# A change to a kernel

A Trainium2 kernel in raw Bass. Each change is traced through the code before it is run; then its result is given, and at the end why.

## The inputs

From the reference program:

~~~python
kernel_name = 'mk_vit_tower_cls_d1_tok_img256_r4_ca5121'
~~~

The reference program's inputs, by name, type and shape:

~~~text
x: float32 [128, 64, 64, 3]
cls_tok: float32 [1, 1, 64]
L0_tok_fc0_w: float32 [3, 32]
L0_tok_fc0_b: float32 [32]
L0_tok_sw0: float32 [32, 32, 20, 20]
L0_tok_cw0: float32 [32, 32]
L0_tok_cb0: float32 [32]
L0_tok_sw1: float32 [32, 32, 20, 20]
L0_tok_cw1: float32 [32, 32]
L0_tok_cb1: float32 [32]
L0_tok_sw2: float32 [32, 32, 20, 20]
L0_tok_cw2: float32 [32, 32]
L0_tok_cb2: float32 [32]
L0_tok_sw3: float32 [32, 32, 20, 20]
L0_tok_cw3: float32 [32, 32]
L0_tok_cb3: float32 [32]
L0_tok_fc1_w: float32 [32, 64]
L0_tok_fc1_b: float32 [64]
L0_tok_fc2_w: float32 [64, 1]
L0_tok_fc2_b: float32 [1]
L0_attn_in_w: float32 [64, 64]
L0_attn_in_b: float32 [64]
L0_attn_ln_g: float32 [64]
L0_attn_ln_b: float32 [64]
L0_attn_inproj_w: float32 [256, 64]
L0_attn_conv_w: float32 [128, 4]
L0_attn_conv_b: float32 [128]
L0_attn_xproj_w: float32 [48, 128]
L0_attn_dtproj_w: float32 [128, 16]
L0_attn_dtproj_b: float32 [128]
L0_attn_A_log: float32 [128, 16]
L0_attn_Dp: float32 [128]
L0_attn_outproj_w: float32 [64, 128]
L0_attn_out_w: float32 [64, 64]
L0_attn_out_b: float32 [64]
L0_attn_oln_g: float32 [64]
L0_attn_oln_b: float32 [64]
L0_ffn_gate_w: float32 [64, 16]
L0_ffn_gate_b: float32 [16]
L0_ffn_w1: float32 [16, 64, 128]
L0_ffn_b1: float32 [16, 128]
L0_ffn_w2: float32 [16, 128, 64]
L0_ffn_b2: float32 [16, 64]
L0_ffn_gamma: float32 [64]
L0_ffn_beta: float32 [64]
~~~

## The kernel

This version passes the check below. Parts that the changes do not touch are left out, as marked.

~~~python
import numpy as np
from contextlib import ExitStack
import concourse.bass as bass
from concourse import mybir
F32 = mybir.dt.float32
ACT = mybir.ActivationFunctionType
ALU = mybir.AluOpType
P = 128
B, H, W, CH, CIN = 128, 64, 64, 32, 3
M = 20
KR = 2 * M
CHUNK = 16
GI = 4
NG = CHUNK // GI
NCHUNK = B // CHUNK
LAYERS = 4
NB = 8
BC = 512
# ... lines 19 to 60 left out
def fno_program(nc, t, nchunk=NCHUNK):
    ctx = ExitStack()
    with ctx:
        def sb(name, shape):
            return ctx.enter_context(nc.sbuf_tensor(name, shape, F32))
        def sem(name):
            return ctx.enter_context(nc.semaphore(name))
# ... lines 68 to 84 left out
        S = sb("S", [P, 2, KG, CHUNK, HALF])
# ... lines 86 to 94 left out
        ev = [ctx.enter_context(nc.psum_tensor(f"ev{i}", [P, BC], F32)) for i in range(4)]
# ... lines 96 to 194 left out
        def _(sp):
            sp.nop().then_inc(stored, 16)
            def load_coords(chunk, g):
                rows = t["coords"][bass.ds(chunk * NG + g, 1), :, :].rearrange("a p n -> (a p) n")
# ... lines 199 to 208 left out
            with nc.allow_non_contiguous_dma(reason="small weights, once"):
                for dst, src in first_sp:
                    sp.dma_start(dst, src).then_inc(first_in, 16)
                load_coords(0, 1)
                sp.wait_ge(dve_cleared, len(zeroed_dve))
                for dst, src in once:
                    sp.dma_start(dst, src).then_inc(mixw_in, 16)
            sp.wait_ge(cleared, 2 + len(zeroed_pool))
            load_mix(0)
            def chunk_loads(chunk, more, last_coords=None):
# ... lines 219 to 233 left out
                for g in range(NG):
                    sp.wait_ge(rows_ready, chunk * NG + g + 2)
                    rows = t["maps"][bass.ds(chunk * NG + g, 1), :, :].rearrange("a p n -> (a p n)")
                    rows = rows.rearrange("(b a i q n w) -> a n i q b w", b=2, a=2, i=NB, q=4, n=2)
# ... lines 238 to 250 left out
        def _(pe):
            pe.nop().then_inc(g1_used, 1)
            pe.wait_ge(first_in, N_FIRST)
            def run(kind, chunk, ev0, ga0, layer):
# ... lines 255 to 313 left out
                def turn_d(g):
                    for i in range(TURN_D):
                        shared = g == 0 and i % 2
                        ps = ga_tile() if shared else ev_tile()
                        for s in range(4):
# ... lines 319 to 321 left out
                            rows = S[:, r, kg, b0:b0 + 2, :].rearrange("p b k -> p (b k)")
# ... lines 323 to 422 left out
                def last_group(g, v_at, fc2_before):
# ... lines 424 to 462 left out
                    at = n["ev"] + (2 if more else 0)
                    pe.wait_ge(ev_taken, ev0 + at - N_EV + 2)
# ... lines 465 to 521 left out
        def _(dve):
# ... lines 523 to 534 left out
            def run(kind, chunk, ev0, ga0, layer):
# ... lines 536 to 541 left out
                def take(dst, src):
                    dve.tensor_copy(dst, src).then_inc(ev_taken, 1)
# ... lines 544 to 576 left out
                def turn_x(g, part=range(0, TURN_X, 2)):
                    for i in part:
                        if kind != "last":
                            dve.wait_ge(xt_ready, xt_done(kind, chunk, layer) + NB * g + 2 * (i // 2) + 2)
                        take(x_X[:, g, BC * i:BC * i + BC], ev_tile()[:, :])
# ... lines 582 to 590 left out
                def maps(g):
                    dve.tensor_scalar(rows_out[:, g, :], ev_tile()[:, :], fc2_bias[:, :], None, ALU.add)\
# ... lines 593 to 629 left out
        def _(act):
            act.wait_ge(cleared, 2)
            with nc.allow_non_contiguous_dma(reason="small weights, once"):
                for dst, src in first_act:
                    act.dma_start(dst, src).then_inc(first_in, 16)
            act.nop().then_inc(ga_taken, 1)
            def run(kind, chunk, ev0, ga0, layer):
                n = 0
                def inverse_h():
                    m = n
                    for i in range(1, INV_T, 2):
                        act.wait_ge(ga_ready, ga0 + m + 1)
                        act.activation(V[0:HALF + KR, :, 4 * i:4 * i + 4],
                                       ga[m % N_GA][0:HALF + KR, :].rearrange("p (c n) -> p n c", n=P), ACT.Copy)\
# ... lines 644 to 646 left out
                if kind != "first":
                    for kg, k0 in [(1, 0), (1, MIX_K), (KG - 1, 0), (3, 0), (3, MIX_K)]:
# ... lines 649 to 653 left out
                        act.activation(s[:, 1, :, :, 1], z[:, :, :, 0], ACT.Copy, scale=-1.0)
                        act.activation(s[:, 1, :, :, 0], z[:, :, :, 1], ACT.Copy)
                        act.activation(s[:, 0], z, ACT.Copy).then_inc(ga_taken, 1)
                        n += 1
                    for i in range(1, TURN_D, 2):
                        act.wait_ge(ga_ready, ga0 + n + 1)
                        k0 = HALF * (4 * i // (2 * KG)) + J * (4 * i % (2 * KG))
                        act.activation(D[:, :, k0:k0 + 16], ga[n % N_GA][:, :].rearrange("p (k c) -> p c k", c=CH),
                                       ACT.Copy).then_inc(ga_taken, 1)
                        n += 1
                    n = inverse_h()
                for g in range(NG):
                    for i in range(NB):
                        act.wait_ge(ga_ready, ga0 + n - i + 2 * (i // 2) + 2)
                        f = ACT.Copy if kind == "first" else ACT.Gelu
                        bc, h0 = i % 2, 16 * (i // 2)
                        blocks = x_X[:, g, 2 * BC * (i // 2):2 * BC * (i // 2) + 2 * BC]
# ... lines 671 to 677 left out
                    def turn_x(i):
# ... lines 679 to 681 left out
                        act.activation(x_X[:, g, BC * i:BC * i + BC], ga[n % N_GA][:, :], ACT.Copy)\
                            .then_inc(ga_taken, 1)
                        return n + 1
                    def fc1(i):
                        for m in range(J * i, J * i + J):
# ... lines 687 to 691 left out
                            act.activation(g1[:, m % N_G1, :], ga[(n + m - J * i) % N_GA][:, :], ACT.Gelu,
                                           bias=fc1_bias[:, :]).then_inc(ga_taken, 1)
                        return n + J
                    def inverse_h_pair(i):
                        act.wait_ge(ga_ready, ga0 + n + 1)
                        act.activation(V[0:HALF + KR, HALF:P, 8 * i:8 * i + 8],
                                       ga[n % N_GA][0:HALF + KR, :].rearrange("p (c n) -> p n c", n=HALF), ACT.Copy)\
# ... lines 699 to 710 left out
DM, DI, DS, DTR, DC, WS = 64, 128, 16, 16, 4, 32
SEQ = H + 1
BLK = 2048
HB = BLK // 2
# ... lines 715 to 717 left out
NE, FF = 16, 128
# ... lines 719 to 721 left out
def token_program(nc, t):
    ctx = ExitStack()
    with ctx:
        def sb(name, shape, dt=F32):
            return ctx.enter_context(nc.sbuf_tensor(name, shape, dt))
        padded = []
        table = {}
        def sem(name, per_block=0):
            table[name] = (ctx.enter_context(nc.semaphore(name)), per_block)
            return name
        loads = []
        def load(name, shape, src):
            tile = sb(name, shape)
            loads.append((tile, src, tile))
            return tile
        def twice(name, cols, src):
            tile = sb(name, [P, cols])
            for hf in range(2):
                loads.append((tile[DM * hf:DM * hf + DM, :], src, tile))
            return tile
        def diagonal(name, rows, cols, src):
            tile = sb(name, [2 * rows, 2 * cols])
            padded.append(tile[:, :])
            for hf in range(2):
                loads.append((tile[rows * hf:rows * hf + rows, cols * hf:cols * hf + cols], src, tile))
            return tile
        def column(name, n, src):
            return load(name, [n, 1], src.rearrange("(p a) -> p a", a=1))
        def columns(name, src):
            return twice(name, 1, src.rearrange("(p a) -> p a", a=1))
        ident = load("t_ident", [P, P], t["dft"][:, 3 * DFT_N + 2 * P:3 * DFT_N + 3 * P])
        center = diagonal("center", DM, DM, t["center"])
        average = diagonal("average", DM, 1, t["average"][:, 0:1])
        iota = load("iota", [P, NE], t["iota"])
        cls = twice("cls", 1, t["cls"])
        in_w = diagonal("in_wt", DM, DM, t["in_w"])
        in_b = columns("in_b", t["in_b"])
        ln_g, ln_b = columns("ln_g", t["ln_g"]), columns("ln_b", t["ln_b"])
        inproj = twice("inproj", 2 * DI, t["inproj"])
# ... lines 761 to 770 stand in the diff
        Dp = column("Dp", DI, t["Dp"])
        outproj = load("outproj", [DI, DM], t["outproj"])
        out_w = diagonal("out_wt", DM, DM, t["out_w"])
        out_b = columns("out_b", t["out_b"])
        oln_g, oln_b = columns("oln_g", t["oln_g"]), columns("oln_b", t["oln_b"])
        gate_w = diagonal("gate_w", DM, NE, t["gate_w"])
        gate_b = sb("gate_b", [P, NE])
        w1 = twice("w1", NE * FF, t["w1"].rearrange("d e f -> d (e f)"))
        b1 = load("b1", [FF, NE], t["b1"])
# ... lines 780 to 782 left out
        eps, std_first = sb("eps", [P, 1]), sb("std_first", [P, 1])
        sel = sb("sel", [P, 32, P], BF16)
        xdt_t = sb("xdt_t", [DTR, DI])
        draw_w = sb("draw_w", [DI, DI])
        NT = HB // P
        raw = sb("raw", [P, NT, P])
        h0, res, nrm, xn, h1, out_t = [sb(n, [P, HB]) for n in ("h0", "res", "nrm", "xn", "h1", "out_t")]
        last_tok = sb("last_tok", [P, B // 2])
        sq = sb("sq", [P, HB])
        cen = sb("cen", [P, HB])
# ... lines 793 to 800 stand in the diff
        du_t = sb("du_t", [P, 2 * NT, DI])
        b_t = sb("b_t", [P, 2 * NT, DS])
        b_du = [sb(f"b_du{i}", [P, NT, DI]) for i in range(2)]
        hc = [sb(f"hc{i}", [DI, HB]) for i in range(2)]
        yz = sb("yz", [DI, BLK])
        bc_t, bc_sum = sb("bc_t", [P, 2, DS]), sb("bc_sum", [P, 2])
        logits = sb("logits", [P, 2 * NT, NE])
        top_v = sb("top_v", [P, 2 * NT, 8])
        top_i = sb("top_i", [P, 2 * NT, 8], U32)
# ... lines 810 to 813 left out
        gate_p = sb("gate_p", [P, NT, 3, 2 * NE], BF16)
        gate_r = sb("gate_r", [P, NT, 2 * NE])
        ident16 = sb("ident16", [P, P], BF16)
        hid = [sb(f"hid{i}", [FF, 2, BC]) for i in range(2)]
        hid_g = [sb(f"hid_g{i}", [FF, 2, BC]) for i in range(2)]
        psA = ctx.enter_context(nc.psum_tensor("psA", [P, BLK], F32))
        psB = ctx.enter_context(nc.psum_tensor("psB", [P, BLK], F32))
        first_tiles = {id(tile) for tile in (ident, center, average, cls, in_w, in_b, ln_g, ln_b, xproj, dtproj, A)}
        early = [(tile, src) for tile, src, of in loads if id(of) in first_tiles]
        later = [(tile, src) for tile, src, of in loads if id(of) not in first_tiles]
        N_ZERO = 1 + len(decay)
        NS_ALL = 2 * DS
        NC = HB // BC
        NM = NC * NE
        early_in, weights_in = sem("early_in"), sem("weights_in")
        zeroed, padded_ready, sel_ready = sem("zeroed"), sem("padded_ready"), sem("sel_ready")
        ident16_ready = sem("ident16_ready")
# ... lines 831 to 836 left out
        turned = sem("turned", NC)
        raw_free = sem("raw_free", NC)
        h0_ready = sem("h0_ready", NC)
        centered = sem("centered", 5 * NC)
        squared = sem("squared", 5 * NC)
        variance = sem("variance", 5 * NC)
        std_ready = sem("std_ready", 5 * NC)
        rstd_ready = sem("rstd_ready", 5 * NC)
        spread = sem("spread", 5 * NC)
        cen_ready = sem("cen_ready", 5 * NC)
        normed = sem("normed", 4 * NC)
        hin_ready = sem("hin_ready", NC)
        res_ready = sem("res_ready", NC)
        x_ready = sem("x_ready", NC)
        z_ready = sem("z_ready", 1)
        sz_ready = sem("sz_ready", 1)
# ... lines 853 to 864 stand in the diff
        du_turned, du_copied = sem("du_turned", NC), sem("du_copied", NC)
        b_scaled = sem("b_scaled", NS_ALL)
        decay_ready = sem("decay_ready", NS_ALL)
        scanned = sem("scanned", NS_ALL)
        hc_ready = sem("hc_ready", NS_ALL)
        y_added = sem("y_added", NS_ALL)
        yz_ready = sem("yz_ready", 1 + NC)
        proj_ready = sem("proj_ready", 2 * NC)
        hr_ready = sem("hr_ready", 3 * NC)
        gl_ready = sem("gl_ready", 1)
        top_ready = sem("top_ready", 1)
        ge_ready = sem("ge_ready", 1)
        gate_ready = sem("gate_ready", 1)
        gateT_ready, gate_copied = sem("gateT_ready", 1), sem("gate_copied", 1)
        gate_split, splitT_ready = sem("gate_split", 1), sem("splitT_ready", 1)
        hid_ready = sem("hid_ready", NM)
        g_ready = sem("g_ready", NM)
        relu_ready = sem("relu_ready", NM)
        gated = sem("gated", NM)
# ... lines 884 to 890 stand in the diff
                body(blk, BLK, WS)
            body(NBLK, TAIL, 1)
        def stand_alone(eng):
            eng.nop().then_inc(S_(wait_passed), 1)
        def counters(eng, blk):
            seen, before = {}, {}
            def base(per):
                if per not in before:
                    before[per] = blk * per if isinstance(blk, int) else eng.snap(blk * per)
                return before[per]
            def wait(name, k=None, unit=1):
                s, per = table[name]
                k = seen.get(name, 0) + 1 if k is None else k
                seen[name] = k
                eng.wait_ge(s, base(per * unit) + k * unit)
            wait.base = base
            return wait
        def S_(name):
            return table[name][0]
        def cut(w):
            return [(c, min(BC, w - c)) for c in range(0, w, BC)]
        def both(tile, w, c=0, n=None, rows=slice(None)):
            return tile[rows, :].rearrange("p (h n) -> p h n", h=2)[:, :, c:c + (w // 2 if n is None else n)]
        def paired(ps, c, n):
            return ps[:, 2 * c:2 * c + 2 * BC].rearrange("p (h n) -> p h n", h=2)[:, :, 0:n]
        def scans(w):
            return 2 if w == BLK else 1
        def piece(tile, w, s, rows=slice(None)):
            return tile[rows, HB * s:HB * s + HB] if w == BLK else both(tile, w, rows=rows)
# ... lines 920 to 924 left out
        def _(pool):
            for tile in padded:
                pool.memset(tile, 0.0).then_inc(S_(padded_ready), 1)
            pool.memset(eps[:, :], EPS).then_inc(S_(zeroed), 1)
# ... lines 929 to 932 left out
            pool.tensor_copy(ident16[:, :], ident[:, :]).then_inc(S_(ident16_ready), 1)
            pool.wait_ge(S_(ident16_ready), 1)
            for q in range(3):
                if q:
                    pool.wait_ge(S_(sel_ready), q)
                r = slice(32 * q, 32 * q + 32)
# ... lines 939 to 941 left out
        def _(sp):
            sp.nop().then_inc(S_(stored), 16)
            gpb = B // GI // NBLK
            def load_raw(blk):
                src = t["maps"][bass.ds(blk * gpb, gpb), :, :].rearrange("g p n -> (g p n)")
                for hf in range(2):
                    sp.dma_start(raw[:, :, DM * hf:DM * hf + DM],
                                 src.rearrange("(h j n w) -> h n j w", h=2, n=P, w=W)[hf]).then_inc(S_(maps_in), 16)
# ... lines 950 to 955 left out
            sp.wait_ge(S_(padded_ready), len(padded))
            with nc.allow_non_contiguous_dma(reason="small weights, once"):
                for dst, src in later:
                    sp.dma_start(dst[tuple(slice(None) for _ in dst.shape)], src).then_inc(S_(weights_in), 16)
                sp.dma_start(gate_b[:, :], t["gate_b"].rearrange("(a e) -> a e", a=1).to_broadcast([P, NE]))\
                    .then_inc(S_(weights_in), 16)
            with sp.Fori(0, NBLK - 1) as blk:
                sp.wait_ge(S_(raw_free), blk * NC + NC)
# ... lines 964 to 973 left out
        def _(pe):
            pe.wait_ge(S_(early_in), 16 * len(early))
            pe.transpose(psB[0:DTR, 0:DI], xproj[:, 0:DTR], ident[:, :]).then_inc(S_(xdt_turned), 1)
            pe.wait_ge(S_(xdt_ready), 1)
            pe.matmul(psB[:, BC:BC + DI], xdt_t[:, :], dtproj[:, :], start=True, stop=True).then_inc(S_(draw_w_made), 1)
            def body(blk, w, win):
                wait = counters(pe, blk)
                hw = w // 2
                nt, tp = max(hw // P, 1), min(hw, P)
                cuts = cut(hw)
                def packed(ps, lhs, rhs, c, n):
                    return pe.matmul(ps[:, c:c + n], lhs[:, :], rhs[:, c:c + n], start=True, stop=True)
                def layernorm(src, after):
                    for c, n in cuts:
                        wait(after)
                        packed(psA, center, src, c, n).then_inc(S_(centered), 1)
                    for c, n in cuts:
                        wait(squared)
                        for j in range(max(n // P, 1)):
                            last = pe.matmul(psB[0:tp, c + 2 * j:c + 2 * j + 2], sq[:, c + P * j:c + P * j + tp],
                                             average[:, :], start=True, stop=True)
                        last.then_inc(S_(variance), 1)
                    for c, n in cuts:
                        wait(rstd_ready)
                        stand_alone(pe)
                        for j in range(c // P, c // P + max(n // P, 1)):
                            for hf in range(2):
                                last = pe.matmul(psB[DM * hf:DM * hf + DM, HB + P * j:HB + P * j + tp],
                                                 rstd[0:tp, 2 * j + hf:2 * j + hf + 1].to_broadcast([tp, DM]),
                                                 ident[0:tp, 0:tp], start=True, stop=True)
                        last.then_inc(S_(spread), 1)
                if w == BLK:
# ... lines 1006 to 1008 left out
                    for j in range(NT):
                        last = pe.transpose(psA[:, P * j:P * j + P], raw[:, j, :], ident[:, :])
                        if (P * j + P) % BC == 0:
                            last.then_inc(S_(turned), 1)
                layernorm(h0, h0_ready)
                for c, n in cuts:
                    wait(normed)
                    packed(psA, in_w, nrm, c, n).then_inc(S_(hin_ready), 1)
                layernorm(res, res_ready)
                pe.wait_ge(S_(weights_in), 16 * (len(later) + 1))
                for c, n in cuts:
                    wait(normed)
                    stand_alone(pe)
                    for hf in range(2):
                        r = slice(DM * hf, DM * hf + DM)
                        at = 2 * c + BC * hf
                        last = pe.matmul(psA[:, at:at + n], inproj[r, 0:DI], nrm[r, c:c + n], start=True, stop=True)
                    last.then_inc(S_(x_ready), 1)
                for c, n in cuts:
                    for hf in range(2):
                        r = slice(DM * hf, DM * hf + DM)
                        last = pe.matmul(psB[:, HB * hf + c:HB * hf + c + n], inproj[r, DI:2 * DI], nrm[r, c:c + n],
                                         start=True, stop=True)
                last.then_inc(S_(z_ready), 1)
                rows = [(HB * hf + c + P * j, P) for c, n in cuts for hf in range(2) for j in range(BC // P)]
                if w < BLK:
                    rows = [(0, hw), (HB, hw)]
                for k, (c, n) in enumerate(cuts):
                    wait(u_ready)
                    for hf in range(2):
                        at = HB * hf + c
# ... lines 1040 to 1063 stand in the diff
                    m = len(rows) // len(cuts)
                    for j in range(m * k, m * k + m):
                        c, n = rows[j]
# ... lines 1067 to 1073 stand in the diff
                    for hf in range(2):
                        last = pe.matmul(psA[:, hw * hf:hw * hf + hw], bc_sum[0:tp, hf:hf + 1].to_broadcast([tp, DI]),
                                         ident[0:tp, 0:tp], start=True, stop=True)
                    last.then_inc(S_(bc_spread), 1)
                pe.wait_ge(S_(sel_ready), 3)
                ws = min(HB, w)
                slots = [psA[:, HB:2 * HB], psB[:, 0:HB], psB[:, HB:2 * HB]]
                for s in range(scans(w) if win > 1 else 0):
                    def spread_c(n, i):
                        for hf in range(2):
                            which = s if w == BLK else hf
                            at, m = (BC * hf, BC) if w == BLK else (hw * hf, hw)
                            c = BC * hf if w == BLK else 0
                            last = pe.matmul(slots[i % 3][:, at:at + m], sel[0:96, DS * which + n, :], parts[:, c:c + m],
                                             start=True, stop=True)
                        last.then_inc(S_(bc_ready), 1)
                    def turn_b(n, i):
                        wait(b_scaled, DS * s + n + 1)
                        stand_alone(pe)
                        for j in range(ws // P if w == BLK else 2):
                            m = P if w == BLK else hw
# ... lines 1095 to 1097 left out
                    def feed(n, which):
                        i = 2 * (DS * s + n) + which
# ... lines 1100 to 1102 left out
                    def add_y(n):
                        wait(hc_ready, DS * s + n + 1)
                        if s and n == 0:
                            wait(yz_ready, s)
                        for c, m in cut(ws):
                            last = pe.matmul(psA[:, c:c + m], ident[:, :], hc[n % 2][:, c:c + m],
                                             start=n == 0, stop=n == DS - 1)
                        last.then_inc(S_(y_added), 1)
                    for n in range(DS):
# ... lines 1112 to 1115 left out
                    add_y(DS - 1)
                for k, (c, n) in enumerate(cuts):
                    wait(yz_ready, scans(w) + k)
                    stand_alone(pe)
                    for hf in range(2):
                        last = pe.matmul(psB[DM * hf:DM * hf + DM, c:c + n], outproj[:, :],
                                         yz[:, HB * hf + c:HB * hf + c + n], start=True, stop=True)
                    last.then_inc(S_(proj_ready), 1)
                for c, n in cuts:
                    wait(hr_ready)
                    packed(psA, out_w, xn, c, n).then_inc(S_(proj_ready), 1)
                layernorm(xn, hr_ready)
                layernorm(h1, normed)
                for c, n in cuts:
                    wait(normed)
                    for j in range(c // P, c // P + max(n // P, 1)):
                        last = pe.matmul(psA[0:tp, 2 * NE * j:2 * NE * j + 2 * NE], xn[:, P * j:P * j + tp], gate_w[:, :],
                                         start=True, stop=True)
                last.then_inc(S_(gl_ready), 1)
                def first(e, c, n):
                    for hf in range(2):
                        r = slice(DM * hf, DM * hf + DM)
                        at = HB + BC * hf
                        last = pe.matmul(psA[:, at:at + n], w1[r, FF * e:FF * e + FF], xn[r, c:c + n],
                                         start=True, stop=True)
                    last.then_inc(S_(hid_ready), 1)
                def gates(i, e, c, n):
                    for hf in range(2):
                        at = HB * (i % 2) + BC * hf
                        last = pe.matmul(psB[:, at:at + n], sel[0:96, NE * hf + e, :], parts[:, c:c + n],
                                         start=True, stop=True)
                    last.then_inc(S_(g_ready), 1)
                def second(i, e, c, n):
                    wait(gated, i + 1)
                    stand_alone(pe)
                    for hf in range(2):
                        last = pe.matmul(psA[DM * hf:DM * hf + DM, c:c + n], w2[:, e, :], hid_g[i % 2][:, hf, 0:n],
# ... lines 1153 to 1158 left out
                for j in range(nt):
                    last = pe.transpose(psB[0:2 * NE, P * j:P * j + tp],
                                        gate[0:tp, 2 * j:2 * j + 2, :].rearrange("p a e -> p (a e)"), ident[0:tp, 0:tp])
                last.then_inc(S_(gateT_ready), 1)
                wait(gate_split)
                for j in range(nt):
                    last = pe.matmul(psB[0:96, HB + P * j:HB + P * j + tp],
                                     gate_p[0:tp, j, :, :].rearrange("p s a -> p (s a)"), ident16[0:tp, 0:tp],
# ... lines 1167 to 1172 left out
                for c, n in cuts:
                    packed(psA, b2, gate_t, c, n)
                wait(parts_ready)
                for i, (e, c, n) in enumerate(steps):
# ... lines 1177 to 1189 left out
        def _(act):
            act.wait_ge(S_(padded_ready), len(padded))
            with nc.allow_non_contiguous_dma(reason="small weights, once"):
                for dst, src in early:
                    act.dma_start(dst[tuple(slice(None) for _ in dst.shape)], src).then_inc(S_(early_in), 16)
            act.wait_ge(S_(early_in), 16 * len(early))
            act.wait_ge(S_(zeroed), N_ZERO)
            act.activation(A[:, :], A[:, :], ACT.Exp).then_inc(S_(a_ready), 1)
            act.wait_ge(S_(consts_ready), 1)
            def body(blk, w, win):
                wait = counters(act, blk)
                hw = w // 2
                nt, tp = max(hw // P, 1), min(hw, P)
                cuts = cut(hw)
                def sqrt_table():
                    act.activation(std_first[:, :], eps[:, :], ACT.Sqrt)
                def layernorm():
                    for c, n in cuts:
                        wait(centered)
                        act.activation(sq[:, c:c + n], psA[:, c:c + n], ACT.Square).then_inc(S_(squared), 1)
                    for c, n in cuts:
                        j, m = 2 * c // P, 2 * max(n // P, 1)
                        wait(variance)
                        act.activation(std[0:tp, j:j + m], psB[0:tp, c:c + m], ACT.Sqrt, bias=eps[0:tp, :])\
                            .then_inc(S_(std_ready), 1)
                    for c, n in cuts:
                        act.activation(cen[:, c:c + n], psA[:, c:c + n], ACT.Copy).then_inc(S_(cen_ready), 1)
                sqrt_table()
                layernorm()
                layernorm()
                wait(z_ready)
                act.activation(both(sz, w), both(psB, w), ACT.Silu).then_inc(S_(sz_ready), 1)
                for c, n in cuts:
# ... lines 1223 to 1240 stand in the diff
                    act.activation(du_t[0:tp, j, :], psA[0:tp, P * j.start:P * j.stop].rearrange("p (j d) -> p j d", d=DI),
                                   ACT.Copy).then_inc(S_(du_copied), 1)
                if win > 1:
                    wait(b_copied)
                    wait(du_copied, len(cuts))
                    stand_alone(act)
                for i in range(DS * scans(w) if win > 1 else 0):
                    s, n = i // DS, i % DS
                    if i >= 2:
                        wait(bc_ready, 2 * i - 3)
                    blocks = [NT * k + NT // 2 * s + j for k in range(NC) for j in range(NT // 2)] if w == BLK else range(2)
                    for j, at in enumerate(blocks):
                        ins = act.activation(b_du[i % 2][0:tp, j, :], du_t[0:tp, at, :], ACT.Copy,
                                             scale=b_t[0:tp, at, n:n + 1])
                    ins.then_inc(S_(b_scaled), 1)
                    if win > 1:
# ... lines 1257 to 1259 left out
                        src = piece(delta, w, s).rearrange("p (a b) -> p a b", b=WS)[:, :, 1:WS]
                        act.activation(d, src, ACT.Exp, scale=A[:, n:n + 1]).then_inc(S_(decay_ready), 1)
# ... lines 1262 to 1265 left out
                act.activation(gw[0:tp, 0, 0:2 * nt], gw[0:tp, 0, 0:2 * nt], ACT.Exp).then_inc(S_(ge_ready), 1)
                i = 0
                for c, n in cuts:
                    for e in range(NE):
# ... lines 1270 to 1272 left out
                        act.activation(hid[i % 2][:, :, 0:n],
                                       psA[:, HB:2 * HB].rearrange("p (h n) -> p h n", h=2)[:, :, 0:n], ACT.Relu,
                                       bias=b1[:, e:e + 1]).then_inc(S_(relu_ready), 1)
                        i += 1
                        if i == 1:
                            wait(gateT_ready)
                            act.activation(gate_t[:, 0:hw], psB[0:2 * NE, 0:hw], ACT.Copy).then_inc(S_(gate_copied), 1)
# ... lines 1280 to 1283 left out
        def _(dve):
            dve.wait_ge(S_(zeroed), N_ZERO)
            dve.wait_ge(S_(xdt_turned), 1)
            dve.tensor_copy(xdt_t[:, :], psB[0:DTR, 0:DI]).then_inc(S_(xdt_ready), 1)
            dve.wait_ge(S_(draw_w_made), 1)
            dve.tensor_copy(draw_w[:, :], psB[:, BC:BC + DI])
            dve.wait_ge(S_(a_ready), 1)
            dve.tensor_scalar(A[:, :], A[:, :], -1.0, None, ALU.mult).then_inc(S_(consts_ready), 1)
            dve.nop().then_inc(S_(out_ready), 1)
            def body(blk, w, win):
                wait = counters(dve, blk)
                n_link = [0]
                hw = w // 2
                nt, tp = max(hw // P, 1), min(hw, P)
                cuts = cut(hw)
                def mark(ins):
                    n_link[0] += 1
                    ins.then_inc(S_(chain), 1)
                    return n_link[0]
                def after(k):
                    dve.wait_ge(S_(chain), wait.base(CHAIN) + k)
                def link(ins):
                    after(mark(ins))
                def layernorm(dst, signal, g=None, b=None, add=None):
                    marks = []
                    for c, n in cuts:
                        j, m = 2 * c // P, 2 * max(n // P, 1)
                        wait(std_ready)
                        dve.reciprocal(rstd[0:tp, j:j + m], std[0:tp, j:j + m]).then_inc(S_(rstd_ready), 1)
                    for c, n in cuts:
                        wait(cen_ready)
                        wait(spread)
                        o, x, scale = dst[:, c:c + n], cen[:, c:c + n], psB[:, HB + c:HB + c + n]
                        if g is None:
                            dve.tensor_tensor(o, x, scale, ALU.mult).then_inc(S_(signal), 1)
                        else:
                            marks.append(mark(dve.scalar_tensor_tensor(out=o, in0=x, scalar=g[:, :], in1=scale,
                                                                       op0=ALU.mult, op1=ALU.mult)))
                    for (c, n), k in zip(cuts, marks):
                        o = dst[:, c:c + n]
                        after(k)
                        if add is None:
                            last = dve.tensor_scalar(o, o, b[:, :], None, ALU.add)
                        else:
                            last = dve.scalar_tensor_tensor(out=o, in0=o, scalar=b[:, :], in1=add[:, c:c + n],
                                                            op0=ALU.add, op1=ALU.add)
# ... lines 1330 to 1342 stand in the diff
                        wait(turned)
                        stand_alone(dve)
                        v = h0[:, c:c + n].rearrange("p (b t) -> p b t", t=H)
                        rows = psA[:, c:c + n].rearrange("p (b t) -> p b t", t=H)
                        dve.tensor_copy(v[:, :, 1:H], rows[:, :, 0:H - 1]).then_inc(S_(raw_free), 1)
                        dve.tensor_copy(v[:, :, 0:1], cls[:, :].rearrange("p (a b) -> p a b", a=1).to_broadcast([P, m, 1]))
                        dve.tensor_copy(last_tok[:, bass.ds(blk * (NC * m) + k * m, m)].rearrange("p (b a) -> p b a", a=1),
                                        rows[:, :, H - 1:H]).then_inc(S_(h0_ready), 1)
                else:
                    dve.wait_ge(S_(h0_ready), NBLK * NC)
                    dve.tensor_copy(h0[:, 0:hw], last_tok[:, :]).then_inc(S_(h0_ready), 1)
                layernorm(nrm, normed)
                for c, n in cuts:
                    wait(hin_ready)
                    dve.tensor_scalar(res[:, c:c + n], psA[:, c:c + n], in_b[:, :], None, ALU.add)\
                        .then_inc(S_(res_ready), 1)
                layernorm(nrm, normed, ln_g, ln_b)
                for c, n in cuts:
                    wait(x_ready)
                    o, x = both(conv, w, c, n), paired(psA, c, n)
                    ins = dve.tensor_scalar(o, x, conv_w[:, DC - 1:DC], None, ALU.mult)
                    if win > 1:
                        for s in range(1, DC):
                            link(ins)
                            for hf in range(2):
                                ow = o[:, hf, :].rearrange("p (a b) -> p a b", b=WS)[:, :, s:WS]
                                xw = x[:, hf, :].rearrange("p (a b) -> p a b", b=WS)[:, :, 0:WS - s]
# ... lines 1370 to 1398 stand in the diff
                    if win == 1:
                        dve.wait_ge(S_(bc_spread), 1)
                        link(dve.tensor_tensor(flat(hc[0], w), both(du, w), flat(psA, w), ALU.mult))
                        link(dve.scalar_tensor_tensor(out=both(yz, w), in0=both(u, w), scalar=Dp[:, :],
                                                      in1=flat(hc[0], w), op0=ALU.mult, op1=ALU.add))
                        dve.tensor_tensor(both(yz, w), both(yz, w), both(sz, w), ALU.mult).then_inc(S_(yz_ready), 1)
                        continue
                    for n in range(DS):
                        i = DS * s + n
                        wait(bc_ready, 2 * i + 1)
                        state, at = hs[i % 2], slots[2 * i % 3]
                        if i >= 2:
                            wait(hc_ready, i - 1)
                        if win > 1:
                            wait(decay_ready, i + 1)
                            dve.tensor_tensor_scan(state[:, :], decay[i % 2][:, :], at[0][:, at[1]:at[1] + HB], 0.0,
                                                   ALU.mult, ALU.add).then_inc(S_(scanned), 1)
                        else:
                            dve.tensor_copy(state[:, 0:w], at[0][:, at[1]:at[1] + w]).then_inc(S_(scanned), 1)
# ... lines 1418 to 1422 left out
                        dve.tensor_tensor(flat(hc[i % 2], w), flat(state, w), flat(slots[k][0], w, slots[k][1]), ALU.mult)\
                            .then_inc(S_(hc_ready), 1)
                    wait(y_added, DS * (s + 1))
                    last_scan = s == scans(w) - 1
                    if w == BLK and last_scan:
                        marks = []
                        for c, n in cuts:
                            at = slice(HB * s + c, HB * s + c + n)
                            marks.append(mark(dve.scalar_tensor_tensor(out=yz[:, at], in0=u[:, at], scalar=Dp[:, :],
                                                                       in1=psA[:, c:c + n], op0=ALU.mult, op1=ALU.add)))
                        for (c, n), k in zip(cuts, marks):
                            at = slice(HB * s + c, HB * s + c + n)
                            after(k)
                            dve.tensor_tensor(yz[:, at], yz[:, at], sz[:, at], ALU.mult).then_inc(S_(yz_ready), 1)
                    else:
                        link(dve.scalar_tensor_tensor(out=piece(yz, w, s), in0=piece(u, w, s), scalar=Dp[:, :],
                                                      in1=flat(psA, w), op0=ALU.mult, op1=ALU.add))
                        dve.tensor_tensor(piece(yz, w, s), piece(yz, w, s), piece(sz, w, s), ALU.mult)\
                            .then_inc(S_(yz_ready), 1)
                for c, n in cuts:
                    wait(proj_ready)
                    dve.tensor_tensor(xn[:, c:c + n], psB[:, c:c + n], res[:, c:c + n], ALU.add).then_inc(S_(hr_ready), 1)
                for c, n in cuts:
                    wait(proj_ready)
                    dve.tensor_scalar(xn[:, c:c + n], psA[:, c:c + n], out_b[:, :], None, ALU.add).then_inc(S_(hr_ready), 1)
                layernorm(h1, normed, oln_g, oln_b, h0)
                layernorm(xn, normed)
                m, a = 2 * nt, slice(0, tp)
                wait(gl_ready)
                link(dve.tensor_tensor(logits[a, 0:m, :], psA[a, 0:NE * m].rearrange("p (i e) -> p i e", e=NE),
                                       gate_b[a, :].rearrange("p (a e) -> p a e", a=1).to_broadcast([tp, m, NE]), ALU.add))
                stand_alone(dve)
                for i in range(m):
                    ins = dve.max(top_v[a, i, :], logits[a, i, :])
                link(ins)
                dve.tensor_tensor(gw[a, 0, 0:m], top_v[a, 0:m, 1], top_v[a, 0:m, 0], ALU.subtract)\
                    .then_inc(S_(top_ready), 1)
                for i in range(m):
                    ins = dve.max_index(top_i[a, i, :], top_v[a, i, :], logits[a, i, :])
                link(ins)
                link(dve.tensor_copy(top_f[a, 0:m, :], top_i[a, 0:m, 0:2]))
                wait(ge_ready)
                link(dve.tensor_scalar(gw[a, 1, 0:m], gw[a, 0, 0:m], 1.0, None, ALU.add))
                link(dve.reciprocal(gw[a, 1, 0:m], gw[a, 1, 0:m]))
                link(dve.tensor_tensor(gw[a, 2, 0:m], gw[a, 0, 0:m], gw[a, 1, 0:m], ALU.mult))
                for k, g in enumerate((gate, gate2)):
                    at = [tp, m, NE]
                    link(dve.tensor_tensor(g[a, 0:m, :], top_f[a, 0:m, k:k + 1].to_broadcast(at),
                                           iota[a, :].rearrange("p (a e) -> p a e", a=1).to_broadcast(at), ALU.is_equal))
                    link(dve.tensor_tensor(g[a, 0:m, :], g[a, 0:m, :],
                                           gw[a, 1 + k, 0:m].rearrange("p (n a) -> p n a", a=1).to_broadcast(at), ALU.mult))
                dve.tensor_tensor(gate[a, 0:m, :], gate[a, 0:m, :], gate2[a, 0:m, :], ALU.add).then_inc(S_(gate_ready), 1)
                wait(gate_ready)
                gate_v = gate[a, 0:m, :].rearrange("p (j h) e -> p j (h e)", h=2)
                link(dve.tensor_copy(gate_p[a, 0:nt, 0, :], gate_v))
                link(dve.tensor_tensor(gate_r[a, 0:nt, :], gate_v, gate_p[a, 0:nt, 0, :], ALU.subtract))
                link(dve.tensor_copy(gate_p[a, 0:nt, 1, :], gate_r[a, 0:nt, :]))
                dve.tensor_tensor(gate_p[a, 0:nt, 2, :], gate_r[a, 0:nt, :], gate_p[a, 0:nt, 1, :], ALU.subtract)\
                    .then_inc(S_(gate_split), 1)
                wait(splitT_ready)
                dve.tensor_copy(parts[:, 0:hw], psB[0:96, HB:HB + hw]).then_inc(S_(parts_ready), 1)
                i = 0
                for c, n in cuts:
                    for e in range(NE):
# ... lines 1487 to 1490 left out
                        at = HB * (i % 2)
                        dve.tensor_tensor(hid_g[i % 2][:, :, 0:n], hid[i % 2][:, :, 0:n],
                                          psB[:, at:at + HB].rearrange("p (h n) -> p h n", h=2)[:, :, 0:n], ALU.mult)\
                            .then_inc(S_(gated), 1)
                        i += 1
                        if i == NE + 2 or i == NE * len(cuts):
                            at = slice(0, min(hw, BC)) if i == NE + 2 or w < BLK else slice(BC, hw)
                            wait(hid_used, NE if i == NE + 2 else i)
                            dve.tensor_tensor(res[:, at], psA[:, at], xn[:, at], ALU.add).then_inc(S_(hr_ready), 1)
                dve.wait_ge(S_(stored), wait.base(32) + 16)
                layernorm(out_t, None, gamma, beta, h1).then_inc(S_(out_ready), 1)
                if w == BLK:
                    assert n_link[0] == CHAIN, n_link
            blocks(dve, body)
def lay_out(x):
# ... lines 1506 to 1510 left out
    out = {
# ... lines 1512 to 1520 left out
        "in_w": f["L0_attn_in_w"].T, "inproj": f["L0_attn_inproj_w"].T, "xproj": f["L0_attn_xproj_w"].T,
        "dtproj": f["L0_attn_dtproj_w"].T, "outproj": f["L0_attn_outproj_w"].T, "out_w": f["L0_attn_out_w"].T,
        "dt_b": f["L0_attn_dtproj_b"],
# ... lines 1524 to 1534 left out
def kernel(**inputs):
# ... lines 1536 to 1540 left out
    t["maps"] = nc.dram_tensor("maps", (B // GI, P, P), F32).ap()
# ... lines 1542 to 1550 left out
~~~

## The check

Each version is built for the chip and then run in the instruction-level simulator with its race detector on. The run must end, and the outputs must be finite and agree with the reference within bounds. A version can fail by a data race, a semaphore race, a deadlock, NaN or inf, wrong values, a read of memory that it has not written, or a refusal by the build. The simulator fills memory that was never written with NaN and refuses most reads of bytes that still belong to an earlier tile. The race detector takes semaphore waits and drains, with what follows from them, as order. Queue order serves between TensorE's matmuls and transposes, except in the row-tile case below; on another engine it does not order a compute instruction's write after an earlier compute instruction's read, whatever the distance. It also counts as data races, when nothing orders them, two engines on one PSUM bank and 32-partition quadrant, reads included; two matmuls from different row tiles of one tiling mode into one bank and quadrant; and two Pool instructions in which different Q7 cores both read or both write the same 16 partitions, the cores being counted from each operand's start partition. A wait on an engine's compute instruction covers its earlier compute instructions. Most reads of SBUF or PSUM bytes last written under another tensor's name are refused, padding included.

## Change 1, to the kernel above

~~~diff
--- before.py
+++ after.py
@@ -761,10 +761,6 @@
         conv_w = load("conv_w", [DI, DC], t["conv_w"])
         conv_b = column("conv_b", DI, t["conv_b"])
         xproj = load("xproj", [DI, DTR + 2 * DS], t["xproj"])
-        xc = sb("xc", [DI, 2, 2 * DS])
-        padded.append(xc[:, :, :].rearrange("p h n -> p (h n)"))
-        for hf in range(2):
-            loads.append((xc[:, hf, DS * hf:DS * hf + DS], t["xproj"][:, DTR + DS:DTR + 2 * DS], xc))
         dtproj = load("dtproj", [DTR, DI], t["dtproj"])
         dt_b = column("dt_b", DI, t["dt_b"])
         A = load("A", [DI, DS], t["A_log"])
@@ -793,8 +789,6 @@
         std, rstd = sb("std", [P, 2 * NT]), sb("rstd", [P, 2 * NT])
         conv, u, sz = sb("conv", [DI, BLK]), sb("u", [DI, BLK]), sb("sz", [DI, BLK])
         parts = sb("parts", [96, HB], BF16)
-        part2 = sb("part2", [32, HB], BF16)
-        rest = sb("rest", [32, HB])
         delta, du = sb("delta", [DI, BLK]), sb("du", [DI, BLK])
         decay = [sb(f"decay{i}", [DI, HB]) for i in range(2)]
         hs = [sb(f"hs{i}", [DI, HB]) for i in range(2)]
@@ -853,12 +847,11 @@
         conv_ready = sem("conv_ready", NC)
         u_ready = sem("u_ready", NC)
         draw_ready = sem("draw_ready", NC)
-        xbc_ready = sem("xbc_ready", 1)
+        c_split, cT_ready = sem("c_split", 1), sem("cT_ready", 1)
         parts_ready = sem("parts_ready", 2)
         abs_ready = sem("abs_ready", NC)
-        pos_ready = sem("pos_ready", NC)
-        exp_ready = sem("exp_ready", 1)
-        ln_ready = sem("ln_ready", 1)
+        exp_ready = sem("exp_ready", NC)
+        ln_ready = sem("ln_ready", NC)
         delta_ready = sem("delta_ready", NC)
         bc_ready = sem("bc_ready", 2 * NS_ALL)
         b_turned, b_copied = sem("b_turned", 1), sem("b_copied", 1)
@@ -884,7 +877,7 @@
         hid_used = sem("hid_used", NM)
         out_ready = sem("out_ready", 1)
         chain = sem("chain")
-        CHAIN = 34
+        CHAIN = 36
         block = ctx.enter_context(nc.Block())
         def blocks(eng, body):
             with eng.Fori(0, NBLK) as blk:
@@ -1040,24 +1033,18 @@
                         last = pe.matmul(psA[:, 2 * c + BC * hf:2 * c + BC * hf + n], draw_w[:, :], u[:, at:at + n],
                                          start=True, stop=True)
                     last.then_inc(S_(draw_ready), 1)
-                    if k == 0:
-                        wait(sz_ready)
-                    for hf in range(2):
-                        at = HB * hf + c
-                        last = pe.matmul(psB[0:2 * DS, c:c + n], xc[:, hf, :], u[:, at:at + n],
-                                         start=hf == 0, stop=hf == 1)
-                last.then_inc(S_(xbc_ready), 1)
+                wait(sz_ready)
                 for j, (c, n) in enumerate(rows):
-                    last = pe.matmul(psB[0:n, HB + DS * j:HB + DS * j + DS], u[:, c:c + n], xproj[:, DTR:DTR + DS],
-                                     start=True, stop=True)
-                if win == 1:
-                    for j, (c, n) in enumerate(rows):
-                        last = pe.matmul(psB[0:n, HB + BC + DS * j:HB + BC + DS * j + DS], u[:, c:c + n],
-                                         xproj[:, DTR + DS:DTR + 2 * DS], start=True, stop=True)
+                    last = pe.matmul(psB[0:n, HB + 2 * DS * j:HB + 2 * DS * j + 2 * DS], u[:, c:c + n],
+                                     xproj[:, DTR:DTR + 2 * DS], start=True, stop=True)
                 last.then_inc(S_(b_turned), 1)
-                wait(pos_ready, len(cuts))
                 if win > 1:
-                    wait(parts_ready)
+                    pe.wait_ge(S_(ident16_ready), 1)
+                    wait(c_split)
+                    for j in range(nt):
+                        last = pe.matmul(psB[0:96, P * j:P * j + P], gate_p[:, j, :, :].rearrange("p s a -> p (s a)"),
+                                         ident16[:, :], start=True, stop=True)
+                    last.then_inc(S_(cT_ready), 1)
                 for k in range(len(cuts) if win > 1 else 0):
                     wait(delta_ready)
                     stand_alone(pe)
@@ -1067,7 +1054,7 @@
                         last = pe.transpose(psA[0:n, P * j:P * j + P], du[:, c:c + n], ident[:, :])
                     last.then_inc(S_(du_turned), 1)
                 if win > 1:
-                    wait(b_copied)
+                    wait(parts_ready)
                     wait(du_copied, len(cuts))
                 else:
                     pe.wait_ge(S_(bc_summed), 1)
@@ -1223,18 +1210,18 @@
                     wait(conv_ready)
                     act.activation(both(u, w, c, n), both(conv, w, c, n), ACT.Silu, bias=conv_b[:, :])\
                         .then_inc(S_(u_ready), 1)
+                act.activation(std_first[:, :], eps[:, :], ACT.Exp)
                 for c, n in cuts:
                     wait(draw_ready)
                     act.activation(both(delta, w, c, n), paired(psA, c, n), ACT.Abs, bias=dt_b[:, :])\
                         .then_inc(S_(abs_ready), 1)
-                wait(b_turned)
+                    wait(abs_ready)
+                    act.activation(both(delta, w, c, n), both(delta, w, c, n), ACT.Exp, scale=-1.0)\
+                        .then_inc(S_(exp_ready), 1)
+                for c, n in cuts:
+                    wait(exp_ready)
+                    act.activation(both(delta, w, c, n), both(delta, w, c, n), ACT.Ln, bias=1.0).then_inc(S_(ln_ready), 1)
                 m = 2 * NT if w == BLK else 2
-                act.activation(b_t[0:tp, 0:m, :], psB[0:tp, HB:HB + DS * m].rearrange("p (j n) -> p j n", n=DS), ACT.Copy)\
-                    .then_inc(S_(b_copied), 1)
-                wait(abs_ready, len(cuts))
-                act.activation(both(delta, w), both(delta, w), ACT.Exp, scale=-1.0).then_inc(S_(exp_ready), 1)
-                wait(exp_ready)
-                act.activation(both(delta, w), both(delta, w), ACT.Ln, bias=1.0).then_inc(S_(ln_ready), 1)
                 for k in range(len(cuts) if win > 1 else 0):
                     wait(du_turned)
                     j = slice(m // len(cuts) * k, m // len(cuts) * (k + 1))
@@ -1330,13 +1317,6 @@
                         if signal is not None:
                             last.then_inc(S_(signal), 1)
                     return None if g is None else last
-                def split(src):
-                    c = slice(0, hw)
-                    link(dve.tensor_copy(parts[0:32, c], src))
-                    link(dve.tensor_tensor(rest[:, c], src, parts[0:32, c], ALU.subtract))
-                    link(dve.tensor_copy(part2[:, c], rest[:, c]))
-                    dve.tensor_copy(parts[32:64, c], part2[:, c])
-                    dve.tensor_tensor(parts[64:96, c], rest[:, c], part2[:, c], ALU.subtract).then_inc(S_(parts_ready), 1)
                 if w == BLK:
                     m = BC // H
                     for k, (c, n) in enumerate(cuts):
@@ -1370,29 +1350,46 @@
                                 ins = dve.scalar_tensor_tensor(out=ow, in0=xw, scalar=conv_w[:, DC - 1 - s:DC - s],
                                                                in1=ow, op0=ALU.mult, op1=ALU.add)
                     ins.then_inc(S_(conv_ready), 1)
+                marks = []
                 for c, n in cuts:
                     wait(abs_ready)
-                    dve.tensor_scalar(both(du, w, c, n), paired(psA, c, n), dt_b[:, :], 0.0, ALU.add, ALU.max)\
-                        .then_inc(S_(pos_ready), 1)
-                wait(xbc_ready)
+                    marks.append(mark(dve.tensor_scalar(both(du, w, c, n), paired(psA, c, n), dt_b[:, :], 0.0,
+                                                        ALU.add, ALU.max)))
+                wait(b_turned)
+                m = len(cuts) * 2 * max(min(hw, BC) // P, 1)
+                bc_v = psB[0:tp, HB:HB + 2 * DS * m].rearrange("p (j s n) -> p s j n", s=2, n=DS)
+                dve.tensor_copy(b_t[0:tp, 0:m, :], bc_v[:, 0]).then_inc(S_(b_copied), 1)
                 if win > 1:
-                    split(psB[0:2 * DS, 0:hw])
+                    c_v = psB[:, HB:HB + BC].rearrange("p (k h j s n) -> p s k j h n", k=NC, h=2, s=2, n=DS)[:, 1]
+                    def rows_of(tile):
+                        return tile.rearrange("p (k j) (h n) -> p k j h n", k=NC, h=2)
+                    for k in range(NC):
+                        ins = dve.tensor_copy(rows_of(gate_p[:, :, 0, :])[:, k], c_v[:, k])
+                    link(ins)
+                    for k in range(NC):
+                        ins = dve.tensor_tensor(rows_of(gate_r[:, :, :])[:, k], c_v[:, k],
+                                                rows_of(gate_p[:, :, 0, :])[:, k], ALU.subtract)
+                    link(ins)
+                    link(dve.tensor_copy(gate_p[:, :, 1, :], gate_r[:, :, :]))
+                    dve.tensor_tensor(gate_p[:, :, 2, :], gate_r[:, :, :], gate_p[:, :, 1, :], ALU.subtract)\
+                        .then_inc(S_(c_split), 1)
                 else:
                     wait(b_copied)
-                    link(dve.tensor_tensor(bc_t[0:tp, :, :], b_t[0:tp, 0:2, :],
-                                           psB[0:tp, HB + BC:HB + BC + 2 * DS].rearrange("p (j n) -> p j n", n=DS),
-                                           ALU.mult))
+                    link(dve.tensor_tensor(bc_t[0:tp, :, :], b_t[0:tp, 0:2, :], bc_v[:, 1], ALU.mult))
                     dve.tensor_reduce(bc_sum[0:tp, :], bc_t[0:tp, :, :], mybir.AxisListType.X, ALU.add)\
                         .then_inc(S_(bc_summed), 1)
-                wait(ln_ready)
-                wait(pos_ready, len(cuts))
-                marks = []
-                for c, n in cuts:
+                pos, marks = marks, []
+                for (c, n), k in zip(cuts, pos):
+                    wait(ln_ready)
+                    after(k)
                     marks.append(mark(dve.tensor_tensor(both(delta, w, c, n), both(delta, w, c, n), both(du, w, c, n), ALU.add)))
                 for (c, n), k in zip(cuts, marks):
                     after(k)
                     dve.tensor_tensor(both(du, w, c, n), both(delta, w, c, n), both(u, w, c, n), ALU.mult)\
                         .then_inc(S_(delta_ready), 1)
+                if win > 1:
+                    wait(cT_ready)
+                    dve.tensor_copy(parts[:, :], psB[0:96, 0:HB]).then_inc(S_(parts_ready), 1)
                 wait(delta_ready, len(cuts))
                 slots = [(psA, HB), (psB, 0), (psB, HB)]
                 for s in range(scans(w)):
~~~

### Trace

1. The diff in order, with BLK = 2048, HB = 1024, BC = 512, NT = 8, NC = 2.
 - Tiles: `xc`, `part2` and `rest` go, along with `xc`'s memset and loads.
 - Semaphores: `xbc_ready` and `pos_ready` go, `c_split` and `cT_ready` come (1 per block), and `exp_ready` and `ln_ready` become NC per block. CHAIN goes from 34 to 36.
 - TensorE: B and C come from one matmul per row block into psB from column HB. C is then transposed through `gate_p` and `ident16` into psB columns 0..1023. The `pos_ready` wait goes, the `parts_ready` wait moves down and replaces `b_copied`.
 - ScalarE: a dummy Exp into `std_first`, then Exp and Ln per cut; the `b_t` copy leaves.
 - VectorE: `split` goes. VectorE now writes `b_t`, splits C into `gate_p`/`gate_r`, and copies `parts`.

2. B and C layout. `rows` has 16 entries in BLK, numbered 8k + 4hf + j. Each writes 32 columns at `HB + 2 * DS * j`, so columns 1024..1535: bank 2 of psB only. `bc_v` splits (j s n) with s = 0 for B, and m = 2·2·4 = 16 matches `b_t`'s 2·NT. ScalarE's block index `NT * k + NT // 2 * s + j` gives the same numbering. In the tail, hw = 64, tp = 64, m = 1·2·1 = 2, columns 1024..1087. The shapes agree.

3. Does C reach `parts` in the order that `sel` expects? `c_v` is p,k,j,h,n with j = 512/(2·2·2·16) = 4. `rows_of(gate_p[:, :, 0, :])` splits 8 into (2, 4) and 32 into (2, 16), with the same k, j, h, n. Block j of the transpose therefore carries tokens 128j of each half, and output row 32·part + 16·h + n. The old `split` put row 16·hf + n in three groups of 32, so `sel[0:96, DS * which + n, :]` still selects the right rows. For k = 1, j = 3 the gate row is 7, columns 896..1023, the last 128 tokens. Values are preserved, and every element of `gate_p`, `gate_r` and `parts[:, :]` is written before use.

4. Operand rules. `c_v[:, k]` has three free dimensions (4, 2, 16); the Python loop over k avoids a fourth. The Trainium skill describes the tensor-tensor layout as three 3-D patterns, with partitions carried separately, so this fits. Each new VectorE op has one PSUM input and SBUF output. The transposing matmul reads bf16 [128, 96] against [128, 128] and writes 96 partitions, 128 columns, within one bank: the form of the existing gate transpose.

5. Is `ident16` ready this early? It was previously first used after `pe.wait_ge(S_(sel_ready), 3)`. The new `pe.wait_ge(S_(ident16_ready), 1)` covers Pool's single increment.

6. Chain count. The old `split` had three links. New: two pos marks, then links after the first copies, after the subtracts and after `gate_p[:, :, 1, :]`: three. The two delta marks stay. 34 − 3 + 2 + 3 = 36, so the assert holds in BLK. Each link follows the second k instruction and a wait on it covers the first.

7. Removed `pos_ready`: can the du transposes overwrite psA while VectorE still reads draw? TensorE waits for `delta_ready` 1. VectorE runs both trips of the delta loop, each with `after(k)` on its pos mark, before the first du product that increments `delta_ready`. Both pos reads have ended, and the Abs reads are behind `abs_ready`. Closed for BLK.
 In the tail TensorE waits only for `bc_summed`. The reduce comes after `link` on `bc_t`, whose chain value lies past the pos mark, so pos is complete there too.

8. psB banks. Writing bank 2 follows `wait(sz_ready)`, after the Silu read of psB. Banks 0 and 1 are written by the C transposes after the same wait and after `c_split`. VectorE's reads of bank 2 precede `c_split`: `b_t` copy, C copies and subtracts all earlier on that queue. VectorE then reads banks 0 and 1 after `wait(cT_ready)`, while TensorE's next work is du transposes into psA. psB is not written again until after `wait(parts_ready)`. No two engines meet in a bank.
 In psA, Abs of cut 1 uses banks 2 and 3 while pos of cut 0 uses banks 0 and 1.

9. Does moving `b_t` to VectorE open a write after ScalarE's reads in the previous block? The last `b_scaled` is waited for by TensorE in `turn_b`, and VectorE waits for `bc_ready` and `y_added` behind that. The write is ordered. ScalarE's new reads sit behind `wait(b_copied)`, retained under `win > 1`; the tail's VectorE read waits for `b_copied` as well.

10. Sharing `gate_p`, `gate_r`. The previous block's TensorE reads of `gate_p` end before `splitT_ready`, which VectorE waited for; that wait also covers the last `gate_r` read through `gate_split`. Within the block, the gate phase rewrites both after `wait(cT_ready)`, itself after `c_split`. `parts` was last read by `gates`, whose final `g_ready` precedes `hid_used`, for which VectorE waits.

11. ScalarE and counters. Exp of cut k waits for `abs_ready` k+1 and Ln for `exp_ready` k+1: two per BLK, one in the tail, matching the bases NBLK·2. VectorE's add for cut k waits for `ln_ready` k+1 and touches only that cut's columns while Ln runs on the other. The dummy Exp rewrites `std_first`; the earlier Sqrt write precedes Square, whose `squared` returns through `variance`, so it is ordered. `parts_ready` gets C as 1 and gates as 2 in BLK, and only gates in the tail, where TensorE's first wait asks for 1.

12. Cycle search. TensorE at `c_split` needs VectorE, which needs `abs_ready` and `b_turned`; `b_turned` is already issued, and so is the `draw_ready` that ScalarE's Abs waits for. VectorE reaches delta with only ScalarE's Ln outstanding. ScalarE then waits for `du_turned`, which TensorE gives after delta. VectorE's `cT_ready` was incremented before TensorE waits for `delta_ready`. `parts_ready` follows from that once VectorE is past its delta loop, with nothing needed from ScalarE after its Ln. No cycle.

13. Lines 920 to 932 and 810 to 813 are left out, so another use of a removed name there cannot be seen. Space shrinks, and the load counts follow `len(padded)` and `len(later)`.

14. Nothing printed leads to a fault. The riskiest access is the du transposes into psA without `pos_ready`; `after(k)` in the delta loop closes it. The `gate_p` reuse is closed by `wait(cT_ready)`. A pass is the forecast.

Verdict before the run: it passes the check (chance of passing: 86 in 100).

### Result

The version passed the check. It also gave the right result on a Trainium2 chip.

## Why change 1 passed

A near version failed with a data race:

~~~text
RaceCondition: Single-core race (core 0)
READ(ident16) without proper synchronization with prior op WRITE(ident16) which is Pool instruction #1042, but this READ is only synchronized with Pool instructions through #1041.
Prior Instruction I-9007 :  PL TensorCopy wait:S[zeroed]>=3 out=[dt.bfloat16@ident16_set:[[128, 128], [1, 128]]] in=[dt.float32@t_ident_set:[[128, 128], [1, 128]]]  update:S[ident16_ready]++1
[cut]
~~~

From that version to this one:

~~~diff
--- before.py
+++ after.py
@@ -1040,4 +1040,5 @@
                 last.then_inc(S_(b_turned), 1)
                 if win > 1:
+                    pe.wait_ge(S_(ident16_ready), 1)
                     wait(c_split)
                     for j in range(nt):
~~~

The change makes TensorE use `ident16` earlier. Before, its only printed use was the gate transpose, behind `pe.wait_ge(S_(sel_ready), 3)`. Pool increments `sel_ready` only after its own `pool.wait_ge(S_(ident16_ready), 1)`, so the bf16 identity was ordered. The C transpose now runs ahead of that wait.

The line that keeps it right is `pe.wait_ge(S_(ident16_ready), 1)`, which meets the increment on `pool.tensor_copy(ident16[:, :], ident[:, :])`. The near version differs by that line alone. Its message names the write I-9007, Pool instruction #1042, with `update:S[ident16_ready]++1`, and a read ordered only through #1041. The reader is cut off; likely it is the first C transpose.

`wait(c_split)` cannot replace the line. VectorE starts after `dve.wait_ge(S_(zeroed), N_ZERO)`, and I-9007 itself waits for `S[zeroed]>=3`. So order through VectorE reaches Pool's memsets but not the copy after them.

The rule, that another engine's write must be ordered by waits before it is read, comes from the check and the message; the Trainium skill also has engines synchronise only through semaphores.

The removed `pos_ready` wait is covered: in BLK by `after(k)` ahead of the `delta_ready` increment, in the tail by the link before `bc_summed`.

The trace in hindsight. Step 5 decided it: it asked whether `ident16` is ready early and closed on the line whose absence failed in the near version. Step 14 nevertheless ranked the du transposes as riskiest.

Step 4 is false in "Each new VectorE op has one PSUM input": the copy into `gate_p[:, :, 1, :]` and the subtract into `gate_p[:, :, 2, :]` read only SBUF. The rule of at most one PSUM tensor input still holds. Step 6's "Each link follows the second k instruction" fits only the first two of the three new links; the one on `gate_p[:, :, 1, :]` follows a single copy, and the count is unaffected. Recounted, CHAIN is 34 − 3 + 2 + 3 = 36, and B and C fill columns 1024 to 1535.

Step 13 left uses of removed names on unprinted lines open; the passing build settles that. It also counts lines 925 to 928, the start of the Pool program, as left out, though they are printed. Steps 3 and 9 lean on unprinted lines too, for the contents of `sel` and the end of `turn_b`.

To carry over. When a change moves the first use of a constant ahead of the wait that used to cover its set-up, find the writer's own semaphore and check that the reading engine waits on it; a wait reached through a third engine may stop one instruction short.
